# A change to a kernel

A Trainium2 kernel in raw Bass. Each change is traced through the code before it is run; then its result is given, and at the end why.

## The inputs

From the reference program:

~~~python
kernel_name = 'mk_dlrm_tower_d1_rec_r8_170c80'
~~~

The reference program's inputs, by name, type and shape:

~~~text
r_dense_t: float32 [512, 256]
ids: int32 [512, 26]
tbl_0: float32 [1250, 64]
tbl_1: float32 [12500, 64]
tbl_2: float32 [125000, 64]
tbl_3: float32 [12500, 64]
tbl_4: float32 [1250, 64]
tbl_5: float32 [1000, 64]
tbl_6: float32 [12500, 64]
tbl_7: float32 [1250, 64]
tbl_8: float32 [12500, 64]
tbl_9: float32 [125000, 64]
tbl_10: float32 [1000, 64]
tbl_11: float32 [1000, 64]
tbl_12: float32 [1250, 64]
tbl_13: float32 [12500, 64]
tbl_14: float32 [12500, 64]
tbl_15: float32 [12500, 64]
tbl_16: float32 [12500, 64]
tbl_17: float32 [1000, 64]
tbl_18: float32 [1000, 64]
tbl_19: float32 [1250, 64]
tbl_20: float32 [1000, 64]
tbl_21: float32 [125000, 64]
tbl_22: float32 [1000, 64]
tbl_23: float32 [1250, 64]
tbl_24: float32 [1000, 64]
tbl_25: float32 [1000, 64]
W_top1: float32 [768, 512]
b_top1: float32 [512]
W_top2: float32 [512, 256]
b_top2: float32 [256]
W_top3: float32 [256, 1]
L0_rec_Wd: float32 [128, 256]
L0_rec_gd: float32 [128]
L0_rec_bd: float32 [128]
L0_rec_Ws: float32 [128, 64]
L0_rec_gs: float32 [128]
L0_rec_bs: float32 [128]
L0_rec_Wsi: float32 [32, 26]
L0_rec_gsi: float32 [32]
L0_rec_bsi: float32 [32]
L0_rec_Wl: float32 [512, 528]
L0_rec_gl: float32 [512]
L0_rec_bl: float32 [512]
~~~

## The kernel

This version passes the check below. Lines that stand in the diff are not repeated here, as marked.

~~~python
from contextlib import ExitStack
import concourse.bass as bass
from concourse import mybir
F32 = mybir.dt.float32
I32 = mybir.dt.int32
ALU = mybir.AluOpType
ACT = mybir.ActivationFunctionType
AX = mybir.AxisListType.X
P = 128
BATCH, NSP, DSP = 512, 26, 64
E, PROJ = 128, 32
FLIN, FOUT = 512, 384
DENSE, H1, H2 = 256, 512, 256
EPS = 1e-5
GS = 4
ROWS = GS * NSP
UG = 4
US = UG * GS
UNITS = BATCH // US
BU = 8
BS = BU * US
BLOCKS = BATCH // BS
PAIRS = BATCH * NSP // P // 2
SLOTS = PAIRS // BLOCKS
# ... lines 25 to 34 stand in the diff
        def ps(name):
# ... lines 36 to 70 stand in the diff
        xmv = sb("xmv", [P, 4, 2])
        xsd = sb("xsd", [P, 4])
        xr = sb("xr", [P, 4])
        xn = sb("xn", [P, 4, E])
        xg = sb("xg", [P, 4, E])
        xb = sb("xb", [P, 4, E])
        xT = sb("xT", [P, BATCH])
        g_sb = sb("g_sb", [P, SLOTS, P])
        sT = sb("sT", [P, SLOTS * P])
        square = sb("square", [P, 2, UG, E])
        ssA = sb("ssA", [P, 2, UG])
        sdA = sb("sdA", [P, 2, UG])
        rA = sb("rA", [P, 2, UG])
        y1 = sb("y1", [ROWS + 1, 2, UG, E])
        sqB = sb("sqB", [P, 2, US * PROJ])
        ssB = sb("ssB", [P, 2, US])
        sdB = sb("sdB", [P, 2, US])
        rB = sb("rB", [P, 2, US])
        T = sb("T", [P, 2, US, PROJ])
        Tx = sb("Tx", [P, 2, US, PROJ])
        Zt = sb("Zt", [P, BLOCKS, JQ, BS])
        sqO = sb("sqO", [P, FC * BS])
        sdO = sb("sdO", [P, BS])
# ... lines 94 to 109 stand in the diff
        wsi_summed = sem("wsi_summed")
        x_mul, x_sd, x_tr = sem("x_mul"), sem("x_sd"), sem("x_tr")
        xT_ready = sem("xT_ready")
        wl_ready = sem("wl_ready")
        pair_transposed, sT_ready = sem("pair_transposed"), sem("sT_ready")
        A_done, A_summed, A_sd, A_recip, y1_ready = (sem(n) for n in ("A_done", "A_summed", "A_sd", "A_recip",
                                                                      "y1_ready"))
        B_done, B_squared, B_summed, B_sd, B_recip = (sem(n) for n in ("B_done", "B_squared", "B_summed", "B_sd",
                                                                       "B_recip"))
        T_normed, T_scaled, T_ready, Tx_ready = (sem(n) for n in ("T_normed", "T_scaled", "T_ready", "Tx_ready"))
        Z_done, Z_kept = sem("Z_done"), sem("Z_kept")
        W_done, W_squared, W_summed, W_sd, W_recip, W_normed, z_ready = (
# ... lines 122 to 146 stand in the diff
                    pool.wait_ge(pair_transposed, k - SLOTS + 1)
                for h in range(2):
                    pool.indirect_dma_start(
                        g_sb[:, k % SLOTS, h * DSP:(h + 1) * DSP], None, table,
                        bass.IndirectOffsetOnAxis(row_id[:, 2 * k + h:2 * k + h + 1], 0),
                    ).then_inc(gathered[k % SLOTS], 16)
# ... lines 153 to 163 stand in the diff
                    pe.wait_ge(y1_ready, u - 1)
                for g in range(2):
                    mm = pe.matmul(psA[m % 2][0:ROWS, g * 2 * E:(g + 1) * 2 * E],
                                   sT[:, (2 * m + g) * ROWS:(2 * m + g + 1) * ROWS], ws_c[:, :],
                                   start=True, stop=True)
# ... lines 169 to 174 stand in the diff
                    mm = pe.matmul(psB[m % 2][:, g * P:(g + 1) * P], y1[:, m % 2, g, :], wsi_c[:, :],
                                   start=True, stop=True)
                mm.then_inc(B_done, 1)
            def inner(u, m):
                pe.wait_ge(Tx_ready, u + 1)
                if u >= 1:
                    pe.wait_ge(Z_kept, u)
                for g in range(UG):
                    mm = pe.matmul(psZ[:, g * P:(g + 1) * P],
                                   T[:, m % 2, g * GS:(g + 1) * GS, :].rearrange("p c i -> p (c i)"),
# ... lines 185 to 277 stand in the diff
            def rows_out(u, m):
                lo, hi = pairs_until(m), pairs_until(m + 1)
                act.wait_ge(pair_transposed, SLOTS * (u // BU) + hi)
                if u >= BU:
                    act.wait_ge(A_done, u - BU + 2)
                act.activation(sT[:, lo * P:hi * P], psT[:, 0:(hi - lo) * P], ACT.Copy).then_inc(sT_ready, 1)
            def squares_a(u, m):
                act.wait_ge(A_done, u + 1)
                for g in range(UG):
                    last = act.activation(square[0:ROWS, m % 2, g, :], psA[m % 2][0:ROWS, g * E:(g + 1) * E], ACT.Square,
                                          accum_out=ssA[0:ROWS, m % 2, g:g + 1])
                last.then_inc(A_summed, 1)
            def deviation_a(u, m):
                act.wait_ge(A_summed, u + 1)
                if u >= 2:
                    act.wait_ge(A_recip, u - 1)
                act.activation(sdA[0:ROWS, m % 2, :], ssA[0:ROWS, m % 2, :], ACT.Sqrt, bias=eps_c[0:ROWS, :],
                               scale=1.0 / E).then_inc(A_sd, 1)
            def squares_b(u, m):
                act.wait_ge(B_done, u + 1)
                if u >= 2:
                    act.wait_ge(B_summed, u - 1)
                act.activation(sqB[:, m % 2, :], psB[m % 2][:, :], ACT.Square).then_inc(B_squared, 1)
            def deviation_b(u, m):
                act.wait_ge(B_summed, u + 1)
                if u >= 2:
                    act.wait_ge(B_recip, u - 1)
                act.activation(sdB[:, m % 2, :], ssB[:, m % 2, :], ACT.Sqrt, bias=eps_c[:, :],
                               scale=1.0 / PROJ).then_inc(B_sd, 1)
            def with_x(u, m):
                if u >= 2:
                    act.wait_ge(Z_done, u - 1)
                else:
                    act.wait_ge(xT_ready, 1)
                act.activation(Tx[:, m % 2, :, 0:1], xT[:, u * US:(u + 1) * US].rearrange("p (s o) -> p s o", o=1),
# ... lines 313 to 338 stand in the diff
                for k in range(KZ):
# ... lines 340 to 395 stand in the diff
                dve.wait_ge(A_sd, u + 1)
                dve.reciprocal(rA[0:ROWS, m % 2, :], sdA[0:ROWS, m % 2, :]).then_inc(A_recip, 1)
            def norm_a(u, m):
                dve.wait_ge(A_recip, u + 1)
                if u >= 2:
                    dve.wait_ge(B_done, u - 1)
                for g in range(UG):
                    last = dve.scalar_tensor_tensor(
                        out=y1[0:ROWS, m % 2, g, :], in0=psA[m % 2][0:ROWS, g * E:(g + 1) * E],
                        scalar=rA[0:ROWS, m % 2, g:g + 1], in1=gs_b[0:ROWS, :], op0=ALU.mult, op1=ALU.mult)
                last.then_inc(y1_ready, 1)
            def sums_b(u, m):
                dve.wait_ge(B_squared, u + 1)
                dve.tensor_reduce(ssB[:, m % 2, :], sqB[:, m % 2, :].rearrange("p (s j) -> p s j", j=PROJ),
                                  AX, ALU.add).then_inc(B_summed, 1)
            def recip_b(u, m):
# ... lines 412 to 429 stand in the diff
                dve.reciprocal(rO[:, :], sdO[:, :]).then_inc(W_recip, 1)
            def norm_w(b):
# ... lines 432 to 456 stand in the diff
            last.then_inc(prep, 1)
            dve.wait_ge(prep, 9)
            for s in range(4):
                last = dve.bn_aggr(xmv[:, s, :], xstat[:, s, :])
            last.then_inc(prep, 1)
            dve.wait_ge(x_sd, 1)
            dve.reciprocal(xr[:, :], xsd[:, :]).then_inc(prep, 1)
            dve.wait_ge(prep, 11)
            for s in range(4):
                last = dve.tensor_scalar(xn[:, s, :], psB[0][:, s * E:(s + 1) * E], xmv[:, s, 0:1], xr[:, s:s + 1],
# ... lines 467 to 473 stand in the diff
            dve.wait_ge(prep, 13)
# ... lines 475 to 514 stand in the diff
    from concourse.bass_utils import run_bass_kernel_spmd
    x = {k: np.asarray(v) for k, v in inputs.items()}
    tables = [x[f"tbl_{n}"] for n in range(NSP)]
    def chunks(a):
        return np.ascontiguousarray(a.reshape(-1, 2, ROWS).transpose(1, 0, 2).reshape(2, PAIRS, P)
                                    .transpose(2, 1, 0).reshape(P, 2 * PAIRS))
    def on_partitions(a):
        return np.ascontiguousarray(a.reshape(-1, P, a.shape[1]).transpose(1, 0, 2))
    def diagonal(a, n):
        d = np.zeros((n, a.shape[0], n, a.shape[1]), a.dtype)
        for i in range(n):
            d[i, :, i, :] = a
        return d.reshape(n * a.shape[0], n * a.shape[1])
    starts = np.cumsum([0] + [t.shape[0] for t in tables[:-1]]).astype(np.int32)
    gather_ones = np.eye(ROWS, ROWS + 1, dtype=np.float32)
    gather_ones[:, ROWS] = 1.0
    q, i, j = np.meshgrid(np.arange(4), np.arange(1, PROJ + 1), np.arange(JQ), indexing="ij")
    j = q * JQ + j
    pairs = PROJ * (PROJ + 1) // 2
    at = np.where(i > j, i * (i - 1) // 2 + j, pairs).reshape(P, JQ)
# ... lines 535 to 558 stand in the diff
    nc = bacc.Bacc("TRN2", target_bir_lowering=False, num_devices=1)
    args = [nc.dram_tensor(f"in_{n}", a.shape, mybir.dt.from_np(a.dtype), kind="ExternalInput").ap()
            for n, a in arrays.items()]
    out = nc.dram_tensor("out_y", (BATCH, 1), F32, kind="ExternalOutput").ap()
    tower(nc, *args, out)
    r = run_bass_kernel_spmd(nc, [{f"in_{n}": a for n, a in arrays.items()}], core_ids=[0])
    return r.results[0]["out_y"]
~~~

## The check

Each version is built for the chip and then run in the instruction-level simulator with its race detector on. The run must end, and the outputs must be finite and agree with the reference within bounds. A version can fail by a data race, a semaphore race, a deadlock, NaN or inf, wrong values, a read of memory that it has not written, or a refusal by the build. The simulator fills memory that was never written with NaN and refuses most reads of bytes that still belong to an earlier tile.

## Change 1, to the kernel above

~~~diff
--- before.py
+++ after.py
@@ -25,10 +25,12 @@
 JQ = PROJ // 4
 KD, KZ, K1, K2 = DENSE // P, FOUT // P, H1 // P, H2 // P
 FC = FLIN // P
+SMALL = [0]
+for width in (KD * E, 2 * E, 2 * E, GS * PROJ, GS * PROJ, ROWS + 1, P, K1 + 2 * K2 + 2 * KZ):
+    SMALL.append(SMALL[-1] + width)
 def pairs_until(m):
     return -(-(m * 2 * ROWS) // P)
-def tower(nc, table, ids, id_base, eye, gather_ones, ws_bd, ws_mask, wsi_bd, wsi_mask, rows, bs_row,
-          dense, wd, wl, cols, w1, w2, out):
+def tower(nc, table, ids, small, rows, bs_rows, dense, wl, w1, w2, out):
     with ExitStack() as ctx:
         def sb(name, shape, dt=F32):
             return ctx.enter_context(nc.sbuf_tensor(name, shape, dt))
@@ -36,35 +38,30 @@
             return ctx.enter_context(nc.psum_tensor(name, [P, 512], F32))
         def sem(name):
             return ctx.enter_context(nc.semaphore(name))
-        ids_sb = sb("ids_sb", [P, 2 * PAIRS], I32)
-        base_sb = sb("base_sb", [P, 2 * PAIRS], I32)
+        ids_sb = sb("ids_sb", [P, 2, 2 * PAIRS], I32)
         row_id = sb("row_id", [P, 2 * PAIRS], I32)
-        eye_sb = sb("eye_sb", [P, P])
-        gones_sb = sb("gones_sb", [ROWS, ROWS + 1])
-        ones = sb("ones", [P, P])
-        ws_sb = sb("ws_sb", [P, 2 * E])
-        wsm_sb = sb("wsm_sb", [P, 2 * E])
-        ws_c = sb("ws_c", [P, 2 * E])
-        wsi_sb = sb("wsi_sb", [ROWS, GS * PROJ])
-        wsim_sb = sb("wsim_sb", [ROWS, GS * PROJ])
-        wsi_0 = sb("wsi_0", [ROWS, GS * PROJ])
-        wsi_c = sb("wsi_c", [ROWS + 1, GS * PROJ])
-        means = sb("means", [P, 4])
-        eps_c = sb("eps_c", [P, 1])
-        rows_sb = sb("rows_sb", [P, 3 * E + 2 * PROJ])
-        gs_b, gd_b, bd_b = (rows_sb[:, n * E:(n + 1) * E] for n in range(3))
-        gsi_b = rows_sb[:, 3 * E:3 * E + PROJ]
-        bsi_b = rows_sb[:, 3 * E + PROJ:3 * E + 2 * PROJ]
-        dense_sb = sb("dense_sb", [P, KD, BATCH])
-        wd_sb = sb("wd_sb", [P, KD, E])
-        wl_sb = sb("wl_sb", [P, JQ, FLIN])
-        wl_mean = sb("wl_mean", [P, 2 * JQ])
-        cols_sb = sb("cols_sb", [P, K1 + 2 * K2 + 2 * KZ])
+        small_sb = sb("small_sb", [P, SMALL[-1]])
+        (wd_f, ws_sb, wsm_sb, wsi_sb, wsim_sb, gones_sb, eye_sb, cols_sb) = (
+            small_sb[:, lo:hi] for lo, hi in zip(SMALL[:-1], SMALL[1:]))
+        wd_sb = wd_f.rearrange("p (k e) -> p k e", k=KD)
         b1_c = cols_sb[:, 0:K1]
         b2_c = cols_sb[:, K1:K1 + K2]
         w3_c = cols_sb[:, K1 + K2:K1 + 2 * K2]
         gl_c = cols_sb[:, K1 + 2 * K2:K1 + 2 * K2 + KZ]
         bl_c = cols_sb[:, K1 + 2 * K2 + KZ:K1 + 2 * K2 + 2 * KZ]
+        rows_sb = sb("rows_sb", [P, 3 * E + 2 * PROJ])
+        gs_b, gd_b, bd_b = (rows_sb[:, n * E:(n + 1) * E] for n in range(3))
+        gsi_b = rows_sb[:, 3 * E:3 * E + PROJ]
+        bsi_b = rows_sb[:, 3 * E + PROJ:3 * E + 2 * PROJ]
+        ones = sb("ones", [P, P])
+        eps_c = sb("eps_c", [P, 1])
+        means = sb("means", [P, 4])
+        ws_c = sb("ws_c", [P, 2 * E])
+        wsi_0 = sb("wsi_0", [ROWS, GS * PROJ])
+        wsi_c = sb("wsi_c", [ROWS + 1, GS * PROJ])
+        dense_sb = sb("dense_sb", [P, KD, BATCH])
+        wl_sb = sb("wl_sb", [P, JQ, FLIN])
+        wl_mean = sb("wl_mean", [P, 2 * JQ])
         w1_sb = sb("w1_sb", [P, KZ + KD, H1])
         w2_sb = sb("w2_sb", [P, K1, H2])
         xstat = sb("xstat", [P, 4, 6])
@@ -94,16 +91,19 @@
         rO = sb("rO", [P, BS])
         zn = sb("zn", [P, KZ, BS])
         zT = sb("zT", [P, KZ, BATCH])
+        hd = sb("hd", [P, K1, BATCH])
+        h1s = sb("h1s", [P, K1, BATCH])
         h1T = sb("h1T", [P, K1, BATCH])
         h2T = sb("h2T", [P, K2, BATCH])
         y_sb = sb("y_sb", [1, BATCH])
-        psT, psZ, psW, psS = ps("psT"), ps("psZ"), ps("psW"), ps("psS")
+        psT, psZ = ps("psT"), ps("psZ")
+        psS = psT[:, 2 * P:2 * P + BS]
+        psW = [ps("psW0"), ps("psW1")]
         psA = [ps("psA0"), ps("psA1")]
         psB = [ps("psB0"), ps("psB1")]
         psH = [psA[0], psA[1], psB[0], psB[1]]
-        d_ids, d_eye, d_ws, d_wsi, d_rows = (sem(n) for n in ("d_ids", "d_eye", "d_ws", "d_wsi", "d_rows"))
-        d_dense, d_wl, d_cols, d_w1, d_w2, d_out = (sem(n) for n in ("d_dense", "d_wl", "d_cols", "d_w1",
-                                                                     "d_w2", "d_out"))
+        d_ids, d_small, d_rows, d_bs, d_dense, d_wl, d_w1, d_w2, d_out = (
+            sem(n) for n in ("d_ids", "d_small", "d_rows", "d_bs", "d_dense", "d_wl", "d_w1", "d_w2", "d_out"))
         gathered = [sem(f"gathered{n}") for n in range(SLOTS)]
         ids_added = sem("ids_added")
         prep = sem("prep")
@@ -122,25 +122,22 @@
             sem(n) for n in ("W_done", "W_squared", "W_summed", "W_sd", "W_recip", "W_normed", "z_ready"))
         h1_done, h1_ready, h2_done, h2_ready, y_done, y_ready = (
             sem(n) for n in ("h1_done", "h1_ready", "h2_done", "h2_ready", "y_done", "y_ready"))
+        hd_done, hd_ready, h1_sum = sem("hd_done"), sem("hd_ready"), sem("h1_sum")
+        WSI_0, WS_C, WSI_C, X_MV = 6, 7, 8, 10
         block = ctx.enter_context(nc.Block())
         @block.sync
         def _(sp):
-            sp.dma_start(ids_sb[:, :], ids).then_inc(d_ids, 16)
-            sp.dma_start(base_sb[:, :], id_base).then_inc(d_ids, 16)
-            sp.dma_start(wd_sb[:, :, :], wd).then_inc(d_dense, 16)
-            sp.dma_start(dense_sb[:, :, :], dense).then_inc(d_dense, 16)
-            sp.dma_start(ws_sb[:, :], ws_bd).then_inc(d_ws, 16)
-            sp.dma_start(wsm_sb[:, :], ws_mask).then_inc(d_ws, 16)
-            sp.dma_start(rows_sb[:, :], rows.broadcast_to([P, rows.shape[1]])).then_inc(d_rows, 16)
-            sp.dma_start(w1_sb[:, :, :], w1).then_inc(d_w1, 16)
+            sp.dma_start(ids_sb[:, :, :], ids).then_inc(d_ids, 16)
+            sp.dma_start(small_sb[:, :], small).then_inc(d_small, 16)
+            sp.dma_start(wl_sb[:, :, :], wl).then_inc(d_wl, 16)
             sp.dma_start(w2_sb[:, :, :], w2).then_inc(d_w2, 16)
             sp.wait_ge(y_ready, 1)
             sp.dma_start(out.rearrange("b o -> o b"), y_sb[:, :]).then_inc(d_out, 16)
             sp.wait_ge(d_out, 16)
         @block.gpsimd
         def _(pool):
-            pool.wait_ge(d_ids, 32)
-            pool.tensor_tensor(row_id[:, :], ids_sb[:, :], base_sb[:, :], ALU.add).then_inc(ids_added, 1)
+            pool.wait_ge(d_ids, 16)
+            pool.tensor_tensor(row_id[:, :], ids_sb[:, 0, :], ids_sb[:, 1, :], ALU.add).then_inc(ids_added, 1)
             pool.wait_ge(ids_added, 1)
             for k in range(PAIRS):
                 if k >= SLOTS:
@@ -153,11 +150,13 @@
         @block.tensor
         def _(pe):
             def transposes(u, m):
-                if m or u:
+                if u:
                     pe.wait_ge(sT_ready, u)
+                if u >= 2 * BU + 6 and m == 6:
+                    pe.wait_ge(W_sd, u // BU - 1)
                 for n, k in enumerate(range(pairs_until(m), pairs_until(m + 1))):
                     pe.wait_ge(gathered[k], 32 * (u // BU + 1))
-                    pe.transpose(psT[:, n * P:(n + 1) * P], g_sb[:, k, :], eye_sb[:, :]).then_inc(pair_transposed, 1)
+                    pe.transpose(psT[:, n * P:(n + 1) * P], g_sb[:, k, :], eye_sb).then_inc(pair_transposed, 1)
             def project(u, m):
                 pe.wait_ge(sT_ready, u + 1)
                 if u >= 2:
@@ -169,6 +168,9 @@
                 mm.then_inc(A_done, 1)
             def mix(u, m):
                 pe.wait_ge(y1_ready, u + 1)
+                if u == 0:
+                    pe.wait_ge(prep, WSI_C)
+                    pe.wait_ge(d_bs, 16)
                 if u >= 2:
                     pe.wait_ge(T_normed, u - 1)
                 for g in range(UG):
@@ -185,93 +187,115 @@
                                    Tx[:, m % 2, g * GS:(g + 1) * GS, :].rearrange("p c j -> p (c j)"),
                                    start=True, stop=True)
                 mm.then_inc(Z_done, 1)
-            def linear(b, lo, hi):
+            def linear(b, lo, hi, s0=0, s1=BS):
                 if lo == 0:
-                    pe.wait_ge(Z_kept, BU * (b + 1))
-                    if b >= 1:
-                        pe.wait_ge(W_normed, b)
-                    else:
+                    pe.wait_ge(Z_kept, BU * b + s1 // US)
+                    if b == 0:
                         pe.wait_ge(wl_ready, 1)
+                    elif b >= 2:
+                        pe.wait_ge(W_normed, b - 1)
                 for n in range(lo, hi):
                     f, j = n // JQ, n % JQ
-                    mm = pe.matmul(psW[:, f * BS:(f + 1) * BS], wl_sb[:, j, f * P:(f + 1) * P], Zt[:, b, j, :],
-                                   start=(j == 0), stop=(j == JQ - 1))
-                if hi == FC * JQ:
+                    mm = pe.matmul(psW[b % 2][:, f * BS + s0:f * BS + s1], wl_sb[:, j, f * P:(f + 1) * P],
+                                   Zt[:, b, j, s0:s1], start=(j == 0), stop=(j == JQ - 1))
+                if hi == FC * JQ and s1 == BS:
                     mm.then_inc(W_done, 1)
             def linear_sums(b):
                 pe.wait_ge(W_squared, b + 1)
-                if b >= 1:
-                    pe.wait_ge(W_sd, b)
                 for f in range(FC):
-                    mm = pe.matmul(psS[:, 0:BS], ones[:, :], sqO[:, f * BS:(f + 1) * BS],
+                    mm = pe.matmul(psS, ones[:, :], sqO[:, f * BS:(f + 1) * BS],
                                    start=(f == 0), stop=(f == FC - 1))
                 mm.then_inc(W_summed, 1)
-            pe.wait_ge(d_dense, 32)
+            def layer1(f, b0, b1):
+                for k in range(KZ):
+                    mm = pe.matmul(psH[f][:, b0 * BS:b1 * BS], w1_sb[:, k, f * P:(f + 1) * P],
+                                   zT[:, k, b0 * BS:b1 * BS], start=(k == 0), stop=(k == KZ - 1))
+                if b1 >= BLOCKS - 1:
+                    mm.then_inc(h1_done, 1)
+            pe.wait_ge(d_dense, 16)
+            pe.wait_ge(d_small, 16)
             for s in range(4):
                 for k in range(KD):
                     mm = pe.matmul(psB[0][:, s * E:(s + 1) * E], dense_sb[:, k, s * P:(s + 1) * P],
                                    wd_sb[:, k, :], start=(k == 0), stop=(k == KD - 1))
             mm.then_inc(x_mul, 1)
-            pe.wait_ge(d_eye, 32)
-            pe.wait_ge(prep, 6)
-            pe.matmul(psW[0:ROWS + 1, 0:GS * PROJ], gones_sb[:, :], wsi_0[:, :], start=True,
+            pe.wait_ge(prep, WSI_0)
+            pe.matmul(psZ[0:ROWS + 1, 0:GS * PROJ], gones_sb[0:ROWS, :], wsi_0[:, :], start=True,
                       stop=True).then_inc(wsi_summed, 1)
+            pe.wait_ge(d_w1, 16)
+            for f in range(K1):
+                if f == 3:
+                    pe.wait_ge(hd_ready, 1)
+                for k in range(KD):
+                    mm = pe.matmul((psA[1], psW[0], psW[1], psA[1])[f][:, :], w1_sb[:, KZ + k, f * P:(f + 1) * P],
+                                   dense_sb[:, k, :], start=(k == 0), stop=(k == KD - 1))
+                mm.then_inc(hd_done, 1)
+                if f == 0:
+                    transposes(0, 0)
+                if f == 2:
+                    pe.wait_ge(prep, WS_C)
+                    project(0, 0)
             def step(t):
-                b, n = (t - 10) // BU, (t - 10) % BU
-                if 0 <= b < BLOCKS - 1 and n < 6:
-                    cut = [0, 6, 12, 17, 22, 27, 32]
-                    linear(b, cut[n], cut[n + 1])
-                if 0 <= t - 2 < UNITS:
-                    inner(t - 2, (t - 2) % BU)
+                b, n = (t - 11) // BU, (t - 11) % BU
+                if 0 <= t + 2 < UNITS:
+                    transposes(t + 2, (t + 2) % BU)
+                if b in (0, 1):
+                    linear(b, 4 * n, 4 * n + 4)
+                if b == 2 and n < 6:
+                    linear(b, 4 * n, 4 * n + 4 if n < 5 else FC * JQ)
+                if t == UNITS + 1:
+                    linear(BLOCKS - 1, 0, FC * JQ, 0, BS // 2)
+                if 0 <= t - 3 < UNITS:
+                    inner(t - 3, (t - 3) % BU)
+                if t == 1:
+                    pe.wait_ge(x_tr, 1)
+                    for s in range(4):
+                        mm = pe.transpose(psZ[:, s * P:(s + 1) * P], xb[:, s, :], eye_sb)
+                    mm.then_inc(x_tr, 1)
                 if 0 <= t < UNITS:
                     mix(t, t % BU)
-                if 0 <= b < BLOCKS - 1 and n == 6:
-                    linear_sums(b)
-                if t == 0:
-                    pe.wait_ge(x_tr, 1)
-                    for s in range(4):
-                        mm = pe.transpose(psS[:, s * P:(s + 1) * P], xb[:, s, :], eye_sb[:, :])
-                    mm.then_inc(x_tr, 1)
                 if 0 <= t + 2 < UNITS:
+                    if t == -1:
+                        pe.wait_ge(hd_ready, 4)
                     project(t + 2, (t + 2) % BU)
-                if 0 <= t + 3 < UNITS:
-                    transposes(t + 3, (t + 3) % BU)
-            for t in range(-3, UNITS + 1):
-                if t == -2:
-                    pe.wait_ge(prep, 8)
+                if b in (1, 2) and n == 0:
+                    linear_sums(b - 1)
+            for t in range(-1, UNITS):
                 step(t)
+            step(UNITS)
+            pe.wait_ge(y1_ready, UNITS)
+            pe.wait_ge(z_ready, 2)
+            layer1(0, 0, 2)
+            layer1(1, 0, 2)
+            step(UNITS + 1)
+            linear_sums(2)
             pe.wait_ge(T_normed, UNITS)
-            pe.wait_ge(y1_ready, UNITS)
-            pe.wait_ge(d_w1, 16)
+            layer1(2, 0, 2)
+            layer1(3, 0, 2)
+            step(UNITS + 2)
+            pe.wait_ge(z_ready, 3)
             for f in range(K1):
-                for k in range(KD):
-                    pe.matmul(psH[f][:, :], w1_sb[:, KZ + k, f * P:(f + 1) * P], dense_sb[:, k, :],
-                              start=(k == 0), stop=False)
-            inner(UNITS - 1, BU - 1)
-            for f in range(K1):
-                for k in range(KZ):
-                    pe.wait_ge(z_ready, BLOCKS - 1)
-                    pe.matmul(psH[f][:, 0:BATCH - BS], w1_sb[:, k, f * P:(f + 1) * P], zT[:, k, 0:BATCH - BS],
-                              start=False, stop=False)
-            linear(BLOCKS - 1, 0, FC * JQ)
+                layer1(f, 2, 3)
+            linear(BLOCKS - 1, 0, FC * JQ, BS // 2, BS)
+            pe.wait_ge(d_w2, 16)
+            psL = (psZ, psW[0])
+            def layer2(b0, b1):
+                for k in range(K1):
+                    pe.wait_ge(h1_ready, k + 1 + (K1 if b1 == BLOCKS else 0))
+                    for f in range(K2):
+                        mm = pe.matmul(psL[f][:, b0 * BS:b1 * BS], w2_sb[:, k, f * P:(f + 1) * P],
+                                       h1T[:, k, b0 * BS:b1 * BS], start=(k == 0), stop=(k == K1 - 1))
+                        if k == K1 - 1:
+                            mm.then_inc(h2_done, 1)
             linear_sums(BLOCKS - 1)
+            layer2(0, BLOCKS - 1)
             pe.wait_ge(z_ready, BLOCKS)
             for f in range(K1):
-                for k in range(KZ):
-                    mm = pe.matmul(psH[f][:, BATCH - BS:BATCH], w1_sb[:, k, f * P:(f + 1) * P],
-                                   zT[:, k, BATCH - BS:BATCH], start=False, stop=(k == KZ - 1))
-                mm.then_inc(h1_done, 1)
-            pe.wait_ge(d_w2, 16)
-            for k in range(K1):
-                pe.wait_ge(h1_ready, k + 1)
-                for f in range(K2):
-                    mm = pe.matmul((psZ, psW)[f][:, :], w2_sb[:, k, f * P:(f + 1) * P], h1T[:, k, :],
-                                   start=(k == 0), stop=(k == K1 - 1))
-                    if k == K1 - 1:
-                        mm.then_inc(h2_done, 1)
+                layer1(f, BLOCKS - 1, BLOCKS)
+            layer2(BLOCKS - 1, BLOCKS)
             for k in range(K2):
-                pe.wait_ge(h2_ready, k + 1)
-                mm = pe.matmul(psS[0:1, :], w3_c[:, k:k + 1], h2T[:, k, :], start=(k == 0), stop=(k == K2 - 1))
+                pe.wait_ge(h2_ready, K2 + k + 1)
+                mm = pe.matmul(psW[1][0:1, :], w3_c[:, k:k + 1], h2T[:, k, :], start=(k == 0), stop=(k == K2 - 1))
             mm.then_inc(y_done, 1)
         @block.scalar
         def _(act):
@@ -313,26 +337,27 @@
                                ACT.Copy)
                 act.wait_ge(T_ready, u + 1)
                 act.activation(Tx[:, m % 2, :, 1:PROJ], T[:, m % 2, :, 0:PROJ - 1], ACT.Copy).then_inc(Tx_ready, 1)
-            def keep_z(u, m):
+            def keep_z(u, m, part):
                 act.wait_ge(Z_done, u + 1)
                 b = u // BU
-                for c in range(GS):
+                for c in part:
                     src = psZ[c * PROJ:(c + 1) * PROJ, :].rearrange("p (g q j) -> p g q j", g=UG, j=JQ)
                     for q in range(4):
                         dst = Zt[q * PROJ:(q + 1) * PROJ, b, :, m * US:(m + 1) * US].rearrange(
                             "p j (g c) -> p g c j", c=GS)
                         last = act.activation(dst[:, :, c, :], src[:, :, 4 * c + q, :], ACT.Copy)
-                last.then_inc(Z_kept, 1)
+                if GS - 1 in part:
+                    last.then_inc(Z_kept, 1)
             def squares_w(b):
                 act.wait_ge(W_done, b + 1)
                 if b >= 1:
                     act.wait_ge(W_summed, b)
-                act.activation(sqO[:, :], psW[:, :], ACT.Square).then_inc(W_squared, 1)
+                act.activation(sqO[:, :], psW[b % 2][:, :], ACT.Square).then_inc(W_squared, 1)
             def deviation_w(b):
                 act.wait_ge(W_summed, b + 1)
                 if b >= 1:
                     act.wait_ge(W_recip, b)
-                act.activation(sdO[:, :], psS[:, 0:BS], ACT.Sqrt, bias=eps_c[:, :],
+                act.activation(sdO[:, :], psS, ACT.Sqrt, bias=eps_c[:, :],
                                scale=1.0 / FLIN).then_inc(W_sd, 1)
             def scale_z(b):
                 act.wait_ge(W_normed, b + 1)
@@ -340,56 +365,68 @@
                     last = act.activation(zT[:, k, b * BS:(b + 1) * BS], zn[:, k, :], ACT.Identity,
                                           bias=bl_c[:, k:k + 1], scale=gl_c[:, k:k + 1])
                 last.then_inc(z_ready, 1)
-            act.dma_start(wsi_sb[:, :], wsi_bd).then_inc(d_wsi, 16)
-            act.dma_start(wsim_sb[:, :], wsi_mask).then_inc(d_wsi, 16)
-            act.dma_start(eye_sb[:, :], eye).then_inc(d_eye, 16)
-            act.dma_start(gones_sb[:, :], gather_ones).then_inc(d_eye, 16)
-            for n in range(2):
-                for g in range(UG):
-                    act.dma_start(y1[ROWS:ROWS + 1, n, g, :], bs_row).then_inc(d_rows, 16)
-            act.dma_start(wl_sb[:, :, :], wl).then_inc(d_wl, 16)
-            act.dma_start(cols_sb[:, :], cols).then_inc(d_cols, 16)
-            act.wait_ge(prep, 10)
+            act.dma_start(dense_sb[:, :, :], dense).then_inc(d_dense, 16)
+            act.dma_start(w1_sb[:, :, :], w1).then_inc(d_w1, 16)
+            act.dma_start(rows_sb[:, :], rows.broadcast_to([P, rows.shape[1]])).then_inc(d_rows, 16)
+            act.dma_start(y1[ROWS:ROWS + 1, :, :, :], bs_rows).then_inc(d_bs, 16)
+            act.wait_ge(prep, X_MV)
             act.activation(xsd[:, :], xmv[:, :, 1], ACT.Sqrt, bias=eps_c[:, :]).then_inc(x_sd, 1)
+            for f in range(K1):
+                if f == 1:
+                    rows_out(0, 0)
+                act.wait_ge(hd_done, f + 1)
+                act.activation(hd[:, f, :], (psA[1], psW[0], psW[1], psA[1])[f][:, :], ACT.Identity,
+                               bias=b1_c[:, f:f + 1]).then_inc(hd_ready, 1)
             def step(t):
+                b, n = (t - 11) // BU, (t - 11) % BU
+                if b in (1, 2) and n == 0:
+                    squares_w(b - 1)
+                if b in (1, 2) and n == 1:
+                    deviation_w(b - 1)
+                if t == UNITS + 1:
+                    squares_w(2)
+                if t == UNITS + 2:
+                    deviation_w(2)
                 if t == 2:
                     act.wait_ge(x_tr, 2)
-                    act.activation(xT[:, :], psS[:, :], ACT.Copy).then_inc(xT_ready, 1)
-                if 0 <= t - 2 < UNITS:
-                    with_x(t - 2, (t - 2) % BU)
-                if 0 <= t + 2 < UNITS:
+                    act.activation(xT[:, :], psZ[:, :], ACT.Copy).then_inc(xT_ready, 1)
+                if 0 <= t - 3 < UNITS:
+                    with_x(t - 3, (t - 3) % BU)
+                if t + 2 < UNITS:
                     rows_out(t + 2, (t + 2) % BU)
                 if 0 <= t + 1 < UNITS:
                     squares_a(t + 1, (t + 1) % BU)
+                    deviation_a(t + 1, (t + 1) % BU)
+                if 0 <= t - 3 < UNITS:
+                    keep_z(t - 3, (t - 3) % BU, (0, 1, 2))
                 if 0 <= t - 1 < UNITS:
                     deviation_b(t - 1, (t - 1) % BU)
-                if 0 <= t + 1 < UNITS:
-                    deviation_a(t + 1, (t + 1) % BU)
-                b, n = (t - 10) // BU, (t - 10) % BU
-                if 0 <= b < BLOCKS - 1 and n == 7:
-                    deviation_w(b)
-                if 0 <= t - 2 < UNITS:
-                    keep_z(t - 2, (t - 2) % BU)
+                if 0 <= t - 3 < UNITS:
+                    keep_z(t - 3, (t - 3) % BU, (3,))
                 if 0 <= t < UNITS:
                     squares_b(t, t % BU)
-                if 0 <= b < BLOCKS - 1 and n == 6:
-                    squares_w(b)
-                if 0 <= b < BLOCKS - 1 and n == 7:
-                    scale_z(b)
-            for t in range(-2, UNITS + 2):
-                if t == 10:
-                    act.wait_ge(d_cols, 16)
+                if (b in (1, 2) and n == 1):
+                    scale_z(b - 1)
+            for t in range(-1, UNITS + 3):
                 step(t)
+            scale_z(2)
+            def relu1(f, s0, s1):
+                act.activation(h1T[:, f, s0:s1], h1s[:, f, s0:s1], ACT.Relu).then_inc(h1_ready, 1)
+            for f in range(K1):
+                act.wait_ge(h1_sum, f + 1)
+                relu1(f, 0, BATCH - BS)
             squares_w(BLOCKS - 1)
             deviation_w(BLOCKS - 1)
             scale_z(BLOCKS - 1)
-            for f in range(K1):
-                act.wait_ge(h1_done, f + 1)
-                act.activation(h1T[:, f, :], psH[f][:, :], ACT.Relu, bias=b1_c[:, f:f + 1]).then_inc(h1_ready, 1)
-            for f in range(K2):
-                act.wait_ge(h2_done, f + 1)
-                act.activation(h2T[:, f, :], (psZ, psW)[f][:, :], ACT.Relu,
-                               bias=b2_c[:, f:f + 1]).then_inc(h2_ready, 1)
+            psL = (psZ, psW[0])
+            for s0, s1 in ((0, BATCH - BS), (BATCH - BS, BATCH)):
+                for f in range(K1 if s0 else 0):
+                    act.wait_ge(h1_sum, K1 + f + 1)
+                    relu1(f, s0, s1)
+                for f in range(K2):
+                    act.wait_ge(h2_done, (K2 if s0 else 0) + f + 1)
+                    act.activation(h2T[:, f, s0:s1], psL[f][:, s0:s1], ACT.Relu,
+                                   bias=b2_c[:, f:f + 1]).then_inc(h2_ready, 1)
         @block.vector
         def _(dve):
             def recip_a(u, m):
@@ -412,18 +449,21 @@
                 dve.wait_ge(B_sd, u + 1)
                 dve.reciprocal(rB[:, m % 2, :], sdB[:, m % 2, :]).then_inc(B_recip, 1)
             def norm_b(u, m):
-                t = T[:, m % 2, :, :]
                 dve.wait_ge(B_recip, u + 1)
                 if u >= 2:
                     dve.wait_ge(Z_done, u - 1)
-                dve.tensor_tensor(t, psB[m % 2][:, :].rearrange("p (s j) -> p s j", j=PROJ),
+                dve.tensor_tensor(T[:, m % 2, :, :], psB[m % 2][:, :].rearrange("p (s j) -> p s j", j=PROJ),
                                   rB[:, m % 2, :].rearrange("p (s o) -> p s o", o=1).broadcast_to([P, US, PROJ]),
                                   ALU.mult).then_inc(T_normed, 1)
+            def scale_b(u, m):
                 dve.wait_ge(T_normed, u + 1)
-                dve.tensor_tensor(t, t, gsi_b.rearrange("p (o j) -> p o j", o=1).broadcast_to([P, US, PROJ]),
+                dve.tensor_tensor(T[:, m % 2, :, :], T[:, m % 2, :, :],
+                                  gsi_b.rearrange("p (o j) -> p o j", o=1).broadcast_to([P, US, PROJ]),
                                   ALU.mult).then_inc(T_scaled, 1)
+            def shift_b(u, m):
                 dve.wait_ge(T_scaled, u + 1)
-                dve.tensor_tensor(t, t, bsi_b.rearrange("p (o j) -> p o j", o=1).broadcast_to([P, US, PROJ]),
+                dve.tensor_tensor(T[:, m % 2, :, :], T[:, m % 2, :, :],
+                                  bsi_b.rearrange("p (o j) -> p o j", o=1).broadcast_to([P, US, PROJ]),
                                   ALU.add).then_inc(T_ready, 1)
             def recip_w(b):
                 dve.wait_ge(W_sd, b + 1)
@@ -432,25 +472,24 @@
                 dve.wait_ge(W_recip, b + 1)
                 if b >= 1:
                     dve.wait_ge(z_ready, b)
-                dve.tensor_tensor(zn[:, :, :], psW[:, 0:KZ * BS].rearrange("p (k s) -> p k s", k=KZ),
+                dve.tensor_tensor(zn[:, :, :], psW[b % 2][:, 0:KZ * BS].rearrange("p (k s) -> p k s", k=KZ),
                                   rO[:, :].rearrange("p (o s) -> p o s", o=1).broadcast_to([P, KZ, BS]),
                                   ALU.mult).then_inc(W_normed, 1)
             dve.memset(eps_c[:, :], EPS).then_inc(prep, 1)
             dve.memset(ones[:, :], 1.0).then_inc(prep, 1)
-            dve.wait_ge(d_wsi, 32)
-            dve.tensor_reduce(means[0:ROWS, 0:1], wsi_sb[:, :], AX, ALU.add).then_inc(prep, 1)
-            dve.wait_ge(d_ws, 32)
-            dve.tensor_reduce(means[:, 1:2], ws_sb[:, :], AX, ALU.add).then_inc(prep, 1)
+            dve.wait_ge(d_small, 16)
+            dve.tensor_reduce(means[0:ROWS, 0:1], wsi_sb[0:ROWS, :], AX, ALU.add).then_inc(prep, 1)
+            dve.tensor_reduce(means[:, 1:2], ws_sb, AX, ALU.add).then_inc(prep, 1)
             dve.wait_ge(prep, 4)
             dve.tensor_scalar(means[0:ROWS, 2:3], means[0:ROWS, 0:1], -1.0 / PROJ, None, ALU.mult)
             dve.tensor_scalar(means[:, 3:4], means[:, 1:2], -1.0 / E, None, ALU.mult).then_inc(prep, 1)
             dve.wait_ge(prep, 5)
-            dve.scalar_tensor_tensor(out=wsi_0[:, :], in0=wsim_sb[:, :], scalar=means[0:ROWS, 2:3],
-                                     in1=wsi_sb[:, :], op0=ALU.mult, op1=ALU.add).then_inc(prep, 1)
-            dve.scalar_tensor_tensor(out=ws_c[:, :], in0=wsm_sb[:, :], scalar=means[:, 3:4],
-                                     in1=ws_sb[:, :], op0=ALU.mult, op1=ALU.add).then_inc(prep, 1)
+            dve.scalar_tensor_tensor(out=wsi_0[:, :], in0=wsim_sb[0:ROWS, :], scalar=means[0:ROWS, 2:3],
+                                     in1=wsi_sb[0:ROWS, :], op0=ALU.mult, op1=ALU.add).then_inc(prep, 1)
+            dve.scalar_tensor_tensor(out=ws_c[:, :], in0=wsm_sb, scalar=means[:, 3:4],
+                                     in1=ws_sb, op0=ALU.mult, op1=ALU.add).then_inc(prep, 1)
             dve.wait_ge(wsi_summed, 1)
-            dve.tensor_copy(wsi_c[:, :], psW[0:ROWS + 1, 0:GS * PROJ]).then_inc(prep, 1)
+            dve.tensor_copy(wsi_c[:, :], psZ[0:ROWS + 1, 0:GS * PROJ]).then_inc(prep, 1)
             dve.wait_ge(x_mul, 1)
             for s in range(4):
                 last = dve.bn_stats(xstat[:, s, :], psB[0][:, s * E:(s + 1) * E])
@@ -467,7 +506,7 @@
                                          ALU.subtract, ALU.mult)
             last.then_inc(prep, 1)
             dve.wait_ge(prep, 12)
-            dve.wait_ge(d_rows, 16 * (1 + 2 * UG))
+            dve.wait_ge(d_rows, 16)
             dve.tensor_tensor(xg[:, :, :], xn[:, :, :],
                               gd_b.rearrange("p (o e) -> p o e", o=1).broadcast_to([P, 4, E]),
                               ALU.mult).then_inc(prep, 1)
@@ -475,40 +514,52 @@
             dve.tensor_tensor(xb[:, :, :], xg[:, :, :],
                               bd_b.rearrange("p (o e) -> p o e", o=1).broadcast_to([P, 4, E]),
                               ALU.add).then_inc(x_tr, 1)
+            dve.wait_ge(d_wl, 16)
+            dve.tensor_reduce(wl_mean[:, 0:JQ], wl_sb[:, :, :], AX, ALU.add).then_inc(prep, 1)
+            dve.wait_ge(prep, 14)
+            dve.tensor_scalar(wl_mean[:, JQ:2 * JQ], wl_mean[:, 0:JQ], 1.0 / FLIN, None,
+                              ALU.mult).then_inc(prep, 1)
+            dve.wait_ge(prep, 15)
             def center_wl(j):
-                if j == 0:
-                    dve.wait_ge(d_wl, 16)
-                    dve.tensor_reduce(wl_mean[:, 0:JQ], wl_sb[:, :, :], AX, ALU.add).then_inc(prep, 1)
-                    dve.wait_ge(prep, 14)
-                    dve.tensor_scalar(wl_mean[:, JQ:2 * JQ], wl_mean[:, 0:JQ], 1.0 / FLIN, None,
-                                      ALU.mult).then_inc(prep, 1)
-                    dve.wait_ge(prep, 15)
                 last = dve.tensor_scalar(wl_sb[:, j, :], wl_sb[:, j, :], wl_mean[:, JQ + j:JQ + j + 1], None,
                                          ALU.subtract)
                 if j == JQ - 1:
                     last.then_inc(wl_ready, 1)
             def step(t):
-                if 0 <= t - 1 < UNITS:
-                    sums_b(t - 1, (t - 1) % BU)
+                if 0 <= t - 2 < UNITS:
+                    norm_b(t - 2, (t - 2) % BU)
                 if 0 <= t < UNITS:
                     recip_a(t, t % BU)
                     norm_a(t, t % BU)
+                if 0 <= t - 2 < UNITS:
+                    scale_b(t - 2, (t - 2) % BU)
+                if 0 <= t - 1 < UNITS:
+                    sums_b(t - 1, (t - 1) % BU)
+                if 0 <= t - 2 < UNITS:
+                    shift_b(t - 2, (t - 2) % BU)
                 if 0 <= t - 1 < UNITS:
                     recip_b(t - 1, (t - 1) % BU)
-                    norm_b(t - 1, (t - 1) % BU)
-                if t == 0:
-                    for j in range(JQ):
-                        center_wl(j)
-                b, n = (t - 10) // BU, (t - 10) % BU
-                if 0 <= b < BLOCKS - 1 and n == 7:
-                    recip_w(b)
-                    norm_w(b)
+                if 0 <= t < JQ:
+                    center_wl(t)
+                b, n = (t - 11) // BU, (t - 11) % BU
+                if b in (1, 2) and n == 1:
+                    recip_w(b - 1)
+                    norm_w(b - 1)
             for t in range(0, UNITS + 2):
                 step(t)
+            recip_w(2)
+            norm_w(2)
+            def add_dense(f, s0, s1):
+                dve.wait_ge(h1_done, (K1 if s0 else 0) + f + 1)
+                dve.tensor_tensor(h1s[:, f, s0:s1], psH[f][:, s0:s1], hd[:, f, s0:s1], ALU.add).then_inc(h1_sum, 1)
+            for f in range(K1):
+                add_dense(f, 0, BATCH - BS)
             recip_w(BLOCKS - 1)
             norm_w(BLOCKS - 1)
+            for f in range(K1):
+                add_dense(f, BATCH - BS, BATCH)
             dve.wait_ge(y_done, 1)
-            dve.tensor_copy(y_sb[:, :], psS[0:1, :]).then_inc(y_ready, 1)
+            dve.tensor_copy(y_sb[:, :], psW[1][0:1, :]).then_inc(y_ready, 1)
 def kernel(**inputs):
     import numpy as np
     import concourse.bacc as bacc
@@ -535,24 +586,22 @@
     wl = x["L0_rec_Wl"].T
     wl = np.concatenate([wl, np.zeros((1, FLIN), wl.dtype)])[at]
     w1 = x["W_top1"]
+    cols = np.concatenate([x["b_top1"].reshape(K1, P), x["b_top2"].reshape(K2, P), x["W_top3"].reshape(K2, P),
+                           x["L0_rec_gl"][:FOUT].reshape(KZ, P), x["L0_rec_bl"][:FOUT].reshape(KZ, P)]).T
+    def full(a):
+        return np.concatenate([a, np.zeros((P - a.shape[0], a.shape[1]), a.dtype)])
     arrays = {
         "table": np.concatenate(tables, axis=0),
-        "ids": chunks(x["ids"]),
-        "id_base": chunks(np.broadcast_to(starts, (BATCH, NSP))),
-        "eye": np.eye(P, dtype=np.float32),
-        "gather_ones": gather_ones,
-        "ws_bd": diagonal(x["L0_rec_Ws"].T, 2),
-        "ws_mask": diagonal(np.ones((DSP, E), np.float32), 2),
-        "wsi_bd": diagonal(x["L0_rec_Wsi"].T, GS),
-        "wsi_mask": diagonal(np.ones((NSP, PROJ), np.float32), GS),
+        "ids": np.stack([chunks(x["ids"]), chunks(np.broadcast_to(starts, (BATCH, NSP)))], axis=1),
+        "small": np.concatenate([full(a) for a in (
+            on_partitions(x["L0_rec_Wd"].T).reshape(P, KD * E),
+            diagonal(x["L0_rec_Ws"].T, 2), diagonal(np.ones((DSP, E), np.float32), 2),
+            diagonal(x["L0_rec_Wsi"].T, GS), diagonal(np.ones((NSP, PROJ), np.float32), GS),
+            gather_ones, np.eye(P, dtype=np.float32), cols)], axis=1),
         "rows": np.concatenate([x[f"L0_rec_{n}"] for n in ("gs", "gd", "bd", "gsi", "bsi")])[None, :],
-        "bs_row": x["L0_rec_bs"][None, :],
+        "bs_rows": np.ascontiguousarray(np.broadcast_to(x["L0_rec_bs"], (1, 2, UG, E))),
         "dense": on_partitions(x["r_dense_t"].T),
-        "wd": on_partitions(x["L0_rec_Wd"].T),
         "wl": wl,
-        "cols": np.ascontiguousarray(np.concatenate([
-            x["b_top1"].reshape(K1, P), x["b_top2"].reshape(K2, P), x["W_top3"].reshape(K2, P),
-            x["L0_rec_gl"][:FOUT].reshape(KZ, P), x["L0_rec_bl"][:FOUT].reshape(KZ, P)]).T),
         "w1": on_partitions(np.concatenate([w1[:FOUT], w1[FLIN:]])),
         "w2": on_partitions(x["W_top2"]),
     }
~~~

### Trace

1. Hunks, in order.
- SMALL prefix sums; `ids_sb` becomes [P,2,104]; `small_sb` packs eight operands; the tower signature changes.
- New `hd`, `h1s`. `psW` becomes two banks, and `psS = psT[:, 256:384]`.
- DMA semaphores: several merged into `d_small`, `d_bs` split off from `d_rows`, `d_dense` with a smaller count.
- PE: x transposes and the wsi sum move to `psZ`; the `hd` product runs in the prelude; `inner` lags 3; `linear` can be split in sample halves; `layer1` and `layer2` are split by batch.
- ACT: `keep_z` split in parts, order changed, two-pass relus.
- DVE: `norm_b` split in three, `center_wl` spread over t=0..7, `add_dense` added.
- Host: `small`, `bs_rows` and stacked ids.

2. Packing. Widths are 256, 256, 256, 128, 128, 105, 128, 14, total 1271. The host concatenates wd, ws, ws mask, wsi, wsi mask, gather_ones, eye, cols: the same order as the unpacked names. `full` pads 104 rows to 128, and readers slice `[0:ROWS]`. The dict order table, ids, small, rows, bs_rows, dense, wl, w1, w2 matches the signature. `cols` holds 4+2+2+3+3 = 14 columns.

3. Space. PSUM names: psT, psZ, psW0, psW1, psA0, psA1, psB0, psB1, which is 8 banks of 2 KiB, exactly full. SBUF grows by 16 KiB per partition for `hd` and `h1s`; the large buffers sum to about 140 KiB, under the roughly 208 KiB usable.

4. Prelude counts. DVE prep: eps 1, ones 2, sums 3 and 4, means 5, wsi_0 6, ws_c 7, wsi_c 8, bn_stats 9, bn_aggr 10, xr 11, xn 12, xg 13, wl 14 and 15. The constants 6, 7, 8, 10 agree. PE waits `prep, WSI_0` before the sum, and DVE copies psZ after `wsi_summed`. Does ACT read `b1_c` before its DMA? `hd_done` comes from PE, which waited `d_small`. The removed d_rows counts for y1's last row become `pe.wait_ge(d_bs, 16)` at u==0 of `mix`.

5. Prelude banks. hd f=0 uses psA1, f=1 psW0, f=2 psW1, f=3 psA1 again after `hd_ready, 1`. `project(0,0)` uses psA0, needs sT_ready 1; ACT issues `rows_out(0,0)` before waiting hd_done 2, and PE issued transposes(0) after f=0, so no cycle. `project(1)` to psA1 waits hd_ready 4, which also frees both psW banks for t=11.

6. psS inside psT: can a transpose and an ACT read meet? Pair counts per m are 2,2,1,2,2,1,2,1, so transposes use columns 0 to 255. `linear_sums(0)` runs at the end of t=19, after `project(21)` has waited sT_ready 22, so rows_out(21) has finished reading. `deviation_w(0)` reads psS at ACT t=20; PE's next psT write is transposes(22), m=6, waiting W_sd ≥ 22//8−1 = 1. At t=27 and t=28 the same holds with u=30 and W_sd 2. After u=31 there are no transposes. linear_sums(3) waits W_squared 4, which ACT issues after scale_z(2), itself behind W_normed 3 and therefore W_sd 3. Closed by value each time. The `first_mm` of a psS group clears the bank's bits, and its four matmuls are consecutive, so no group is broken.

7. Steady-state cycle check, middle t. PE: transposes(t+2), inner(t−3), mix(t), project(t+2). ACT: with_x(t−3), rows_out(t+2), squares_a/deviation_a(t+1), keep_z 0..2, deviation_b(t−1), keep_z 3, squares_b(t). DVE: norm_b(t−2), recip_a, norm_a(t), scale_b, sums_b(t−1), shift_b, recip_b(t−1).
- with_x(t−3) needs shift_b from DVE t−1. inner needs that and Z_kept from ACT t−1.
- squares_a(t+1) needs project of PE t−1. keep_z needs inner of PE t.
- norm_b(t−2) needs recip_b of DVE t−1. deviation_b(t−1) needs sums_b of DVE t, whose squares_b ended ACT t−1.
- mix(t) needs norm_a(t) and norm_b(t−2), both in DVE t.
Every edge goes back a step or earlier within one, so it cannot lock.

8. Buffer reuse. rB[m%2] is rewritten by recip_b(u) at DVE t=u+1; its reader norm_b(u−2) ran at t=u and `scale_b` waited T_normed u−1. ssB is rewritten by sums_b(u) at t=u+1, after recip_b(u−2) had waited B_sd u−1. T is guarded by Z_done u−1, psB by T_normed u−1. Splitting keep_z leaves Z_kept on c=3, last on ACT's strict FIFO queue.

9. psZ: x transposes at PE t=1 follow prep 8 (waited at mix 0). ACT copies xT at t=2; inner(0) at t=3 needs Tx_ready 1, after `xT_ready`. Fine.

10. linear. b=0 runs t=11..18 in psW0 after Z_kept 8 and wl_ready (t=7). b=1 runs t=19..26 in psW1. b=2 runs t=27..32 after W_normed 1, with 4·5+12 = 32 pieces. squares_w at ACT 19, 27, 33 has its W_done from the step before. b=3's first half, t=33, waits Z_kept 24+4 = 28 and W_normed 2. Does it race keep_z(30)? It reads columns 0:64 of block 3; units 28 and later write columns 64 and up: disjoint bytes, interleaved by stride. The second half waits Z_kept 32; only it increments W_done to 4. Its start clears bits, not the first half's data.

11. Tail. psA takes layer1(0/1) after y1_ready 32; psB takes layer1(2/3) after T_normed 32. Block 2 follows z_ready 3 and raises h1_done 1..4. DVE adds read 0:384; PE writes 384:512 of those banks only after layer2's h1_ready 4, hence h1_sum 4. hd is visible through PE's hd_ready 4. psL = psZ, psW0: Z_kept 32 and z_ready 3 precede. Does layer2(3,4) collide with ACT's first h2 reads? It waits h1_ready 5, from a relu issued after both reads on ACT's FIFO. The output product uses psW1 after z_ready 4, and h2_ready 3 and 4 cover all four h2T writes.

12. Tail liveness. ACT: relu ×4 (h1_done 1..4 already issued), squares_w(3), deviation_w, scale_z, h2 first part, relu ×4, h2 second. DVE: norm_w(2), adds, norm_w(3), adds. PE: layer1, linear, sums(3), layer2, z_ready 4, layer1, layer2. No backward edge appears. h1T equals relu(psH + hd) with the bias in hd, the same sum as before.

13. Forecast: the version should pass. The riskiest access is psS in the transposes' bank, closed by `pe.wait_ge(W_sd, u // BU - 1)` and by project's sT_ready wait. Residual doubt is the strided Zt overlap, which is disjoint by bytes.

Verdict before the run: it passes the check (chance of passing: 86 in 100).

### Result

The version passed the check.

## Why change 1 passed

A near version failed with a data race:

~~~text
RaceCondition: Single-core race (core 0)
WRITE(g_sb) without proper synchronization with prior op READ(g_sb) which is PE instruction #24, but this WRITE is only synchronized with PE instructions through #20. The current op is SDMA packets on SWDGE queue 0 (qPoolDynamic) engines 0,1,2,3,4,5,6,7,8,9,10,11,12,13,14,15 (#30 on engine 0).
Prior Instruction I-454 :  PE Matmult wait:S[gathered2]>=32 out=[dt.float32@psT_set:[[512, 128], [1, 128]]] in=[dt.float32@small_sb_set+1129:[[1271, 128], [1, 128]], dt.float32@g_sb_set+256:[[1664, 128], [1, 128]]] start_tensor_calc=True stop_tensor_calc=True is_transpose=True tile_size=(128, 128) tile_position=(0, 0)  update:S[pair_transposed]++1
[cut]
~~~

From that version to this one:

~~~diff
--- before.py
+++ after.py
@@ -236,5 +236,4 @@
                     pe.wait_ge(prep, WS_C)
                     project(0, 0)
-                    transposes(1, 1)
             def step(t):
                 b, n = (t - 11) // BU, (t - 11) % BU
@@ -376,6 +375,4 @@
                 if f == 1:
                     rows_out(0, 0)
-                if f == 3:
-                    rows_out(1, 1)
                 act.wait_ge(hd_done, f + 1)
                 act.activation(hd[:, f, :], (psA[1], psW[0], psW[1], psA[1])[f][:, :], ACT.Identity,
@@ -396,5 +393,5 @@
                 if 0 <= t - 3 < UNITS:
                     with_x(t - 3, (t - 3) % BU)
-                if t >= 0 and t + 2 < UNITS:
+                if t + 2 < UNITS:
                     rows_out(t + 2, (t + 2) % BU)
                 if 0 <= t + 1 < UNITS:
@@ -411,7 +408,5 @@
                 if (b in (1, 2) and n == 1):
                     scale_z(b - 1)
-            squares_a(0, 0)
-            deviation_a(0, 0)
-            for t in range(0, UNITS + 3):
+            for t in range(-1, UNITS + 3):
                 step(t)
             scale_z(2)
~~~

The easiest place to break is reuse of a gathered slot. `SLOTS` is 13, so pair 15 refills slot 2 after `pool.wait_ge(pair_transposed, k - SLOTS + 1)`, that is, at 3. This is a bare count. It holds only if each pair is transposed exactly once and in order. Here `transposes(0, 0)` in the prelude gives 1 and 2, and `transposes(t + 2, (t + 2) % BU)` at t = -1 gives 3 and 4 for slots 2 and 3.

The near version also had `transposes(1, 1)` after `project(0, 0)`, while `for t in range(-1, UNITS)` on PE still issued unit 1. The extra call already brought the count to 3 and 4, so the second read of slot 2, which makes the count 5, was unordered with the refill.

The message fits: the read waits on gathered2 at `g_sb_set+256`, which is slot 2. Its PE #24 lies four past #20: slot 2, slot 3, two `hd` matmuls for f = 3, then slot 2 again (numbering inferred, likely). The rule comes from the code and the message: a counted wait does not protect reads issued after the increment it waits for. What the near version would do on a chip was not run.

The trace in hindsight. The forecast was right. The recount agrees on 1271 columns, the pair counts 2,2,1,2,2,1,2,1, the prep constants, the W_sd values and the Zt columns. Steps 5 to 11 settle the moved PSUM tenants and the buffer reuse. The gap is that no step counted `pair_transposed` against the Pool wait, although step 5 walked the very prelude where the near version broke. The open doubt in step 13, the strided overlap of linear's first half with keep_z in `Zt`, is settled for the simulator by the pass: samples 0 to 63 against 64 and up. No step rests on a guess at left-out lines.

To carry over. When a change moves the first trips of a pipelined loop into a prelude, list every call of each unit in the prelude and in the loop, and recount each semaphore that another queue uses as a progress number. A repeated producer call advances that count without protecting the repeated read.
